# A change to a kernel

A Trainium2 kernel in raw Bass. Each change is traced through the code before it is run; then its result is given, and at the end why.

## The inputs

From the reference program:

~~~python
kernel_name = 'mk_gnn_preln_d4_gnn_r32_7301e0'
~~~

The reference program's inputs, by name, type and shape:

~~~text
x: float32 [3125, 128]
src: int32 [50000]
dst: int32 [50000]
edge_weight: float32 [50000]
L0_gnn_W: float32 [4, 128]
L0_gnn_a: float32 [4, 256]
L2_gnn_W1: float32 [8, 128, 64]
L2_gnn_a1: float32 [8, 128]
L2_gnn_W2: float32 [512, 128]
L2_gnn_a2: float32 [256]
L3_gnn_W1: float32 [128, 256]
L3_gnn_b1: float32 [256]
L3_gnn_g1: float32 [256]
L3_gnn_be1: float32 [256]
L3_gnn_W2: float32 [256, 256]
L3_gnn_b2: float32 [256]
L3_gnn_g2: float32 [256]
L3_gnn_be2: float32 [256]
L3_gnn_W3: float32 [256, 128]
L3_gnn_b3: float32 [128]
~~~

## The kernel

This version passes the check below. Parts that the changes do not touch are left out, as marked.

~~~python
from contextlib import ExitStack
import concourse.bass as bass
from concourse import mybir
F32 = mybir.dt.float32
F16 = mybir.dt.float16
BF16 = mybir.dt.bfloat16
I32 = mybir.dt.int32
ALU = mybir.AluOpType
ACT = mybir.ActivationFunctionType
AX = mybir.AxisListType
P = 128
N = 3125
D = 128
E = 50000
NB = -(-N // P)
# ... lines 16 to 24 left out
class Ctx:
    spent = []
    def __init__(self, nc, stack, stage):
        self.nc, self.stack, self.stage, self.sems = nc, stack, stage, []
# ... lines 29 to 31 left out
    def sb(self, name, shape, dt=F32):
        return self.stack.enter_context(self.nc.sbuf_tensor(f"{self.stage}_{name}", shape, dt))
    def ps(self, name, shape=(P, 512), dt=F32):
        return self.stack.enter_context(self.nc.psum_tensor(f"{self.stage}_{name}", list(shape), dt))
    by_gather = []
    def gather_sem(self, name):
        self.by_gather.append(self.sem(name))
# ... lines 39 to 41 left out
    def sem(self, name):
        self.sems.append(self.nc.alloc_semaphore(f"{self.stage}_{name}"))
# ... lines 44 to 54 left out
def prepare_edges(nc, src, dst, range_dram, K, h, gam, feat, sums, passed, rec_dram):
    with ExitStack() as stack:
# ... lines 57 to 107 left out
        def _(dve):
            done = [0]
            def step(ins):
                done[0] += 1
                ins.then_inc(v, 1)
                dve.wait_ge(v, done[0])
# ... lines 114 to 156 left out
            step(dve.tensor_tensor(last[:, :], last[:, :], span[:, :, 0], ALU.subtract))
# ... lines 158 to 201 left out
class Trail:
# ... lines 203 to 210 left out
    def advance(self, steps):
        self.settle()
        next(steps, None)
# ... lines 214 to 237 left out
def layer_norm(nc, K, h, stage, sums, passed, w, a_all, wa, w_dram, a_dram):
    with ExitStack() as stack:
        c = Ctx(nc, stack, stage)
        heads, _, F = w_dram.shape
        sq = c.sb("sq", [P, NB, D])
        product = c.sb("product", [P, heads, 2, F])
        mean, var, rstd = c.sb("mean", [P, NB]), c.sb("var", [P, NB]), c.sb("rstd", [P, NB])
# ... lines 245 to 249 left out
        def _(dve):
            step = Chain(dve, v)
            step(dve.tensor_reduce(mean[:, :], x[:, :, :], AX.X, ALU.add))
            step(dve.tensor_scalar(mean[:, :], mean[:, :], 1.0 / D, None, ALU.mult))
            step(dve.tensor_tensor(hd, x[:, :, :], mean[:, :].unsqueeze(2).to_broadcast([P, NB, D]), ALU.subtract))
            step(dve.tensor_tensor(sq[:, :, :], hd, hd, ALU.mult))
            step(dve.tensor_reduce(var[:, :], sq[:, :, :], AX.X, ALU.add))
            step(dve.tensor_scalar(var[:, :], var[:, :], 1.0 / D, 1e-5, ALU.mult, ALU.add))
# ... lines 258 to 272 left out
        def _(act):
# ... lines 274 to 276 left out
            act.activation(rstd[:, :], var[:, :], ACT.Sqrt).then_inc(a, 1)
HIGH_BITS = -4096
TANH_ONE = 7.99881172180175781
def halves(step, dve, a, high, low):
    step(dve.tensor_scalar(high.bitcast(I32), a.bitcast(I32), HIGH_BITS, None, ALU.bitwise_and))
    step(dve.tensor_tensor(low, a, high, ALU.subtract))
def product_error(step, dve, p, error, a2, b2, tmp):
    (ah, al), (bh, bl) = a2, b2
    step(dve.tensor_tensor(error, ah, bh, ALU.mult))
    step(dve.tensor_tensor(error, error, p, ALU.subtract))
# ... lines 287 to 289 left out
def add_product_once(step, dve, out, c, p, error, s, t, u):
    step(dve.tensor_tensor(s, p, c, ALU.add))
    step(dve.tensor_tensor(t, s, p, ALU.subtract))
    step(dve.tensor_tensor(u, s, t, ALU.subtract))
    step(dve.tensor_tensor(u, p, u, ALU.subtract))
    step(dve.tensor_tensor(t, c, t, ALU.subtract))
# ... lines 296 to 298 left out
class Division:
    GROUP = 5
    GROUPS = NB // GROUP
    def __init__(self, c, a, b, small, big):
        self.a, self.b = a, b
        self.inv, self.bh, self.bl = small
        self.q, self.qh, self.ql, self.m, self.high, self.low = big
# ... lines 306 to 309 left out
    def on_vector(self, step, dve):
# ... lines 311 to 313 left out
        def high_part(g):
# ... lines 315 to 317 left out
            for w in (bh, bl):
                step(dve.tensor_tensor(self.at(m, g), self.at(qh, g), wide(w, g), ALU.mult))
                step(dve.tensor_tensor(self.at(a, g), self.at(a, g), self.at(m, g), ALU.subtract))
        def low_part(g):
            for n, product in enumerate((self.high, self.low)):
                dve.wait_ge(self.lowered, 2 * g + n + 1)
                step(dve.tensor_tensor(self.at(a, g), self.at(a, g), self.at(product, g), ALU.subtract))
# ... lines 325 to 354 left out
def root_once(step, dve, root, v, cols):
    inv, rh, rl, e, m = (t[:, :] for t in cols)
    r, v = root[:, :], v[:, :]
    for last in (False, True):
        step(dve.tensor_scalar(r, r, 1e-30, None, ALU.max))
        step(dve.reciprocal(inv, r))
        halves(step, dve, r, rh, rl)
        step(dve.tensor_tensor(m, rh, rh, ALU.mult))
        step(dve.tensor_tensor(e, v, m, ALU.subtract))
        step(dve.scalar_tensor_tensor(m, rh, 2.0, rl, ALU.mult, ALU.mult))
        step(dve.tensor_tensor(e, e, m, ALU.subtract))
        step(dve.tensor_tensor(m, rl, rl, ALU.mult))
        step(dve.tensor_tensor(e, e, m, ALU.subtract))
        step(dve.scalar_tensor_tensor(m, e, 0.5, inv, ALU.mult, ALU.mult))
# ... lines 369 to 399 stand in the diff
        marks = []
        division = Division(c, h, root, cols[0:3], big)
        block = stack.enter_context(nc.Block())
# ... lines 403 to 415 stand in the diff
            step(dve.tensor_scalar(h, h, 0.0, None, ALU.max))
        if beside is not None:
            @block.gpsimd
            def _(pool):
# ... lines 420 to 426 stand in the diff
    heads = w_col.shape[1]
    LANES, RING, STRIPS = 8, 4, 7
    with ExitStack() as stack:
        c = Ctx(nc, stack, "once")
        ah, al = c.sb("ah", [P, heads, 2]), c.sb("al", [P, heads, 2])
        turned_h, hh = (c.sb(n, [P, NP])[:, :] for n in ("turned_h", "hh"))
        HALF = NP // 2
        part_banks = c.ps("part", (P, 4 * 512))
        part = part_banks[:, 0:HALF]
        rows = c.sb("rows", [P, 6 * NP])
        p_rows = rows[:, 0:4 * NP].rearrange("p (k s n) -> p k s n", k=2, s=2)
# ... lines 438 to 444 left out
        acc, s, t, u = (c.sb(n, [P, 2, NB, LANES])[:, :, :, :] for n in ("acc", "s", "t", "u"))
# ... lines 446 to 460 left out
        def _(pool):
            put_records(pool, K, table, PUT_BEFORE, ET, listed)
# ... lines 463 to 472 left out
            wait_landed(pool, listed, ET)
# ... lines 474 to 540 left out
        def _(dve):
            step = Chain(dve, v)
            def errors(k):
                dve.wait_ge(scaled, k + 1)
                for half in range(2):
                    at = slice(half * HALF, (half + 1) * HALF)
                    step(dve.tensor_scalar(part.bitcast(I32), hh[:, at].bitcast(I32), HIGH_BITS, None, ALU.bitwise_and))
                    for side in range(2):
# ... lines 549 to 553 left out
                        step(dve.scalar_tensor_tensor(es, part, ah[:, k, side:side + 1], p_rows[:, k % 2, side, at], ALU.mult, ALU.subtract))
                        step(dve.scalar_tensor_tensor(es, part, al[:, k, side:side + 1], es, ALU.mult, ALU.add))
                    step(dve.tensor_tensor(part, hh[:, at], part, ALU.subtract))
# ... lines 557 to 562 left out
            def sums(k):
                dve.wait_ge(taken, STRIPS * (4 * k + 5))
                step(dve.tensor_copy(acc, p[:, :, :, 0:LANES]))
                for i in range(1, D // LANES):
                    at = slice(i * LANES, (i + 1) * LANES)
                    add_product_once(step, dve, acc, acc, p[:, :, :, at], e[:, :, :, at], s, t, u)
                dve.sem_inc(added, 1)
                for w in (4, 2, 1):
                    two = acc[:, :, :, 0:2 * w].rearrange("p s b (l t) -> p s b l t", t=2)
# ... lines 572 to 574 left out
                    if w > 1:
                        step(dve.tensor_copy(acc[:, :, :, 0:w], s[:, :, :, 0:w]))
# ... lines 577 to 587 left out
                step(dve.tensor_tensor(out, h[:, at, :].unsqueeze(2).to_broadcast([P, RECORD_GROUP, heads, D]),
                                       w_bank.unsqueeze(1).to_broadcast([P, RECORD_GROUP, heads, D]), ALU.mult))
                dve.sem_inc(record_made, 1)
            step(dve.tensor_copy(ident16[:, :], K["ident"][:, :]))
            step(dve.tensor_copy(own[:, :, :], s_col[:, :, :]))
            for k in range(3):
                step(dve.tensor_copy(split[:, :, k, :], own[:, :, :]))
                if k < 2:
                    step(dve.tensor_tensor(own[:, :, :], own[:, :, :], split[:, :, k, :], ALU.subtract))
            dve.sem_inc(parted, 1)
            dve.memset(y_flat, 0.0)
# ... lines 599 to 605 stand in the diff
LOAD_ROWS = SLOT_ROWS // 4
GROUP_E = 8
GROUPS_E = 49
ROUND_MAGIC = 12582912.0
TOP_DEGREE = 4000.0
RECORD = 4 * (D + 1) + 4
RECORD_GROUP = 5
KEY_STEP = 4096.0
PARTS3 = 3 * NB
def read_edges(nc, src, dst, weight, low_dram, K):
    with ExitStack() as stack:
# ... lines 617 to 734 left out
def order_nodes(nc, K, row_dram):
    ON_DVE = 12
    with ExitStack() as stack:
# ... lines 738 to 762 left out
        gathered, based = c.sem("gathered"), c.sem("based")
        degree = K["carry"][:, GROUPS_E, :]
        marks = {}
# ... lines 766 to 781 left out
        def split_count(step, dve, out_r, out_k, a):
            step(dve.tensor_scalar(out_k, a, 1.0 / 2048, ROUND_MAGIC, ALU.mult, ALU.add))
            step(dve.tensor_scalar(out_k, out_k, -ROUND_MAGIC, 2048.0, ALU.add, ALU.mult))
            step(dve.tensor_tensor(out_r, a, out_k, ALU.subtract))
        @block.vector
        def _(dve):
# ... lines 788 to 793 left out
            step(dve.tensor_tensor(key[:, :], key[:, :], node[:, :], ALU.subtract))
            step(dve.tensor_scalar(low_key[:, :], key[:, :], -1.0, None, ALU.mult))
            marks["key"] = step.n
# ... lines 797 to 803 left out
            marks["turned"] = step.n
# ... lines 805 to 820 left out
            marks["hot"] = step.n
            dve.wait_ge(gathered, 1)
            step(dve.tensor_copy(deg_s[:, :], p_valued[:, 2 * NB:3 * NB]))
            step(dve.tensor_tensor(deg_s[:, :], deg_s[:, :], p_valued[:, 3 * NB:4 * NB], ALU.add))
            marks["deg_s"] = step.n
# ... lines 826 to 833 left out
            marks["most"] = step.n
# ... lines 835 to 848 left out
            step(dve.tensor_tensor(K["before"][:, :, 0:GROUP_E, :], K["before"][:, :, 0:GROUP_E, :],
                                   full.unsqueeze(2).to_broadcast([P, GROUPS_E, GROUP_E, NB]), ALU.add))
        @block.tensor
        def _(pe):
            pe.wait_ge(v, marks["key"])
            pe.transpose(p_turn[0:NB, 0:P], key[:, :], K["ident"][:, :]).then_inc(turned, 1)
            pe.wait_ge(v, marks["hot"])
# ... lines 856 to 858 left out
            last.then_inc(gathered, 1)
            pe.wait_ge(v, marks["deg_s"])
            pe.transpose(p_turn[0:NB, P:2 * P], deg_s[:, :], K["ident"][:, :]).then_inc(turned, 1)
            pe.wait_ge(shaped, 3)
            pe.wait_ge(v, marks["most"])
# ... lines 864 to 871 left out
        def _(sp):
            sp.wait_ge(v, marks["turned"])
# ... lines 874 to 884 left out
def wait_landed(eng, landed, count):
    for k in range(IN_FLIGHT):
        eng.wait_ge(landed[k], 16 * ((count - k + IN_FLIGHT - 1) // IN_FLIGHT))
def put_records(pool, K, table, first, end, listed):
    for t in range(first, end):
        lanes = min(P, E - t * P)
        pool.indirect_dma_start(table, bass.IndirectOffsetOnAxis(ap=K["place"][0:lanes, t:t + 1], axis=0),
                                K["record"][0:lanes, t, :], None).then_inc(listed[t % IN_FLIGHT], 16)
        K["spacing"].keep(pool)
def blank_table(nc, K, table):
    n_passes = nc.values_load(K["passes"][0:1, 0:1], min_val=1, max_val=MOST_PASSES)
    with nc.Fori(0, n_passes) as turn:
        with ExitStack() as stack:
            blanked = Ctx(nc, stack, "blank").sem("blanked")
            with nc.Block() as block:
                @block.sync
                def _(sp):
                    blank = K["zero"].bitcast(I32)[0:LOAD_ROWS, 0:2 * P]
                    sp.dma_start(slot_rows(table, turn), blank.unsqueeze(1).to_broadcast([LOAD_ROWS, 4, 2 * P])).then_inc(blanked, 16)
                    sp.wait_ge(blanked, 16)
# ... lines 905 to 910 stand in the diff
        ident16 = c.sb("ident16", [P, P], F16)
# ... lines 912 to 917 stand in the diff
        zeroed, gathered = c.sem("zeroed"), c.lanes("gathered")
        x = K["x"]
        block = stack.enter_context(nc.Block())
        tiles = GROUPS_E * GROUP_E
        def low_of(t):
            return K["low_wide"][:, t * P:(t + 1) * P]
        @block.gpsimd
        def _(pool):
            pool.memset(earlier[:, :, :], 0.0).then_inc(begun, 1)
            pool.wait_ge(begun, 1)
            pool.affine_select(out=earlier[:, :, :], in_=earlier[:, :, :], compare_op=ALU.is_ge, fill=-1.0,
                               base=-1, pattern=[[0, 4], [1, P]], channel_multiplier=-1).then_inc(begun, 1)
            pool.memset(x[:, NB - 1, :], 0.0).then_inc(zeroed, 1)
            pool.wait_ge(zeroed, 1)
            for b in range(NB):
                pool.indirect_dma_start(x[:, b, :], None, x_dram, bass.IndirectOffsetOnAxis(ap=K["order"][:, b:b + 1], axis=0),
                                        bounds_check=N - 1, oob_is_err=False).then_inc(gathered[b % IN_FLIGHT], 16)
                K["spacing"].keep(pool)
            wait_landed(pool, gathered, NB)
        @block.vector
# ... lines 938 to 944 stand in the diff
                step(dve.tensor_tensor(picked[:, g % 2, :, :, :], view, hot, ALU.mult))
                dve.sem_inc(taken, 1)
# ... lines 947 to 952 stand in the diff
                if q >= EQUAL:
                    pe.wait_ge(masked, q - EQUAL + 1)
                bank = p_equal[q % EQUAL]
                pe.matmul(bank[:, :], ident16[:, :], earlier[:, :, :].rearrange("p a b -> p (a b)"), start=True, stop=True)
                for i in range(4):
                    last = add_product(pe, bank[:, i * P:(i + 1) * P], low_of(4 * q + i), low_of(4 * q + i))
                last.then_inc(equal, 1)
            def look_up(q):
                g, half = q // 2, q % 2
                bank = p_found[g % FOUND]
                if half == 0:
# ... lines 964 to 1017 left out
def ball_points(nc, K, feat, h, gam):
    with ExitStack() as stack:
        c = Ctx(nc, stack, "ball")
        big = [c.sb(f"big{k}", [P, NB, D])[:, :, :] for k in range(6)]
        acc = c.sb("acc", [P, NB, 16])
        norm, th, s2 = c.sb("norm", [P, NB]), c.sb("th", [P, NB]), c.sb("s2", [P, NB])
        cols = [c.sb(f"col{k}", [P, NB]) for k in range(5)]
        v, a = c.sem("v"), c.sem("a")
        marks = []
        division = Division(c, h[:, :, :], norm, cols[0:3], big)
        block = stack.enter_context(nc.Block())
        def wide(t):
            return t[:, :].unsqueeze(2).to_broadcast([P, NB, D])
        @block.vector
        def _(dve):
            step = Chain(dve, v)
            step(dve.tensor_tensor(big[0], h[:, :, :], h[:, :, :], ALU.mult))
            sum_by_windows(step, dve, big[0], acc, s2)
            marks.append(step.n)
            dve.wait_ge(a, 1)
            root_once(step, dve, norm, s2, cols)
            step(dve.tensor_scalar(norm[:, :], norm[:, :], 1e-15, None, ALU.max))
            step(dve.tensor_scalar(cols[0][:, :], norm[:, :], 20.0, None, ALU.min))
            marks.append(step.n)
            dve.wait_ge(a, 3)
            near, e, m = cols[0][:, :], cols[1][:, :], cols[2][:, :]
            step(dve.tensor_scalar(e, e, 1.0, None, ALU.add))
            step(dve.reciprocal(e, e))
            step(dve.tensor_scalar(e, e, -2.0, 1.0, ALU.mult, ALU.add))
            step(dve.tensor_tensor(e, e, th[:, :], ALU.subtract))
            step(dve.scalar_tensor_tensor(m, near, 1.0, e, ALU.is_ge, ALU.mult))
            step(dve.tensor_tensor(th[:, :], th[:, :], m, ALU.add))
            step(dve.scalar_tensor_tensor(th[:, :], norm[:, :], TANH_ONE, th[:, :], ALU.is_ge, ALU.max))
            step(dve.tensor_tensor(h[:, :, :], h[:, :, :], wide(th), ALU.mult))
            division.on_vector(step, dve)
            step(dve.tensor_tensor(big[0], h[:, :, :], h[:, :, :], ALU.mult))
            sum_by_lanes(step, dve, big[0], acc, s2)
            step(dve.tensor_scalar(s2[:, :], s2[:, :], -1.0, 1.0, ALU.mult, ALU.add))
            step(dve.tensor_scalar(s2[:, :], s2[:, :], 1e-15, None, ALU.max))
            step(dve.reciprocal(gam[:, :], s2[:, :]))
            step(dve.tensor_scalar(gam[:, :], gam[:, :], 2.0, None, ALU.mult))
            step(dve.tensor_scalar(feat[:, :, 0, D], gam[:, :], -1.0, None, ALU.add))
        @block.scalar
        def _(act):
            act.wait_ge(v, marks[0])
            act.activation(norm[:, :], s2[:, :], ACT.Sqrt).then_inc(a, 1)
            act.wait_ge(v, marks[1])
            act.activation(th[:, :], norm[:, :], ACT.Tanh).then_inc(a, 1)
            act.activation(cols[1][:, :], cols[0][:, :], ACT.Exp, scale=2.0).then_inc(a, 1)
            division.on_scalar(act)
def blend_and_count(nc, c, table, rec_dram, ct_dram, K, passed, sums, turn):
    PART, PARTS_KEPT, LAG = 8, 13, 3
# ... lines 1070 to 1085 left out
    gathered = [c.gather_sem(f"gathered{k}") for k in range(PARTS_KEPT)]
# ... lines 1087 to 1100 left out
    with nc.Block() as block:
        @block.gpsimd
        def _(pool):
            pool.iota(when_i[:, :], [[1, SLOT_ROWS]], base=0, channel_multiplier=0).then_inc(counting, 1)
            pool.wait_ge(ready, 1)
            for t in range(SLOT_ROWS):
# ... lines 1107 to 1109 left out
                pool.indirect_dma_start(got[:, t % KEPT, :], None, rec_dram,
                                        bass.IndirectOffsetOnAxis(ap=slot[:, t:t + 1], axis=0)).then_inc(gathered[part % PARTS_KEPT], 16)
# ... lines 1112 to 1114 left out
        def _(dve):
# ... lines 1116 to 1135 left out
            def add_row(t):
                part = t // PART
                if t % PART == 0:
                    dve.wait_ge(gathered[part % PARTS_KEPT], 16 * PART * (part // PARTS_KEPT + 1))
# ... lines 1140 to 1211 left out
        def _(sp):
            sp.dma_start(raw[:, :, :], slot_rows(table, turn)).then_inc(loaded, 16)
# ... lines 1214 to 1218 left out
def add_midpoints(nc, K, sums):
    top = 1.0 - 1e-7
    with ExitStack() as stack:
        c = Ctx(nc, stack, "log")
        sq, pt = c.sb("sq", [P, NB, D]), c.sb("pt", [P, NB, D])
        cols = {n: c.sb(n, [P, NB]) for n in ("den", "sign", "n2", "norm", "u", "w", "t", "inv", "lg")}
# ... lines 1225 to 1230 left out
        def _(dve):
            step = Chain(dve, v)
            den, sign, n2, norm, u, w, t, inv, lg = (cols[n][:, :] for n in cols)
# ... lines 1234 to 1257 left out
            step(dve.tensor_scalar(norm, norm, 1e-15, None, ALU.max))
            two_artanh(norm)
            step(dve.tensor_scalar(t, lg, 0.25, None, ALU.mult))
            scalar_done()
            step(dve.reciprocal(inv, norm))
# ... lines 1263 to 1267 left out
            step(dve.tensor_scalar(norm, norm, 1e-15, None, ALU.max))
            two_artanh(norm)
            step(dve.reciprocal(inv, norm))
# ... lines 1271 to 1274 left out
        def _(act):
            n2, norm, u, t, lg = (cols[n][:, :] for n in ("n2", "norm", "u", "t", "lg"))
            for at, out, src, func in ((11, norm, n2, ACT.Sqrt), (17, lg, u, ACT.Ln), (18, t, t, ACT.Tanh),
                                       (23, norm, n2, ACT.Sqrt), (29, lg, u, ACT.Ln)):
                act.wait_ge(v, at)
                act.activation(out, src, func).then_inc(a, 1)
def second_layer(nc, K, src, dst, range_dram, table, rec_dram, ct_dram):
    with ExitStack() as stack:
# ... lines 1283 to 1285 left out
        layer_norm_once(nc, K, h[:, :, :], "norm1")
        gam = c.sb("gam", [P, NB])
        ball_points(nc, K, feat, h, gam)
        with ExitStack() as inner:
# ... lines 1290 to 1296 left out
            with nc.Fori(0, n_passes) as turn:
                with ExitStack() as s:
                    blend_and_count(nc, Ctx(nc, s, "blend"), table, rec_dram, ct_dram, K, passed, sums, turn)
                end_pass(nc)
        add_midpoints(nc, K, sums)
def exp_once(step, dve, t, scale, out, tmp):
# ... lines 1303 to 1305 left out
    yield
    step(dve.tensor_scalar(k, t, 1.44269504088896341, ROUND_MAGIC, ALU.mult, ALU.add))
    yield
    step(dve.tensor_scalar(k, k, -ROUND_MAGIC, None, ALU.add))
    yield
    step(dve.scalar_tensor_tensor(y, k, -0.693359375, t, ALU.mult, ALU.add))
    yield
    step(dve.scalar_tensor_tensor(y, k, 2.12194440e-4, y, ALU.mult, ALU.add))
    yield
    step(dve.tensor_tensor(z, y, y, ALU.mult))
    yield
    step(dve.tensor_scalar(p, y, 1.9875691500e-4, None, ALU.mult))
    yield
    for coef in (1.3981999507e-3, 8.3334519073e-3, 4.1665795894e-2, 1.6666665459e-1):
        step(dve.scalar_tensor_tensor(p, p, coef, y, ALU.add, ALU.mult))
        yield
    step(dve.tensor_scalar(p, p, 5.0000001201e-1, None, ALU.add))
    yield
    for whole, high, low in ((p, ph, pl), (z, zh, zl)):
        step(dve.tensor_scalar(high.bitcast(I32), whole.bitcast(I32), HIGH_BITS, None, ALU.bitwise_and))
        yield
        step(dve.tensor_tensor(low, whole, high, ALU.subtract))
        yield
    step(dve.tensor_tensor(p, p, z, ALU.mult))
    yield
    step(dve.tensor_tensor(e, ph, zh, ALU.mult))
    yield
    step(dve.tensor_tensor(e, e, p, ALU.subtract))
    yield
    for one, other in ((ph, zl), (pl, zh), (pl, zl)):
        step(dve.tensor_tensor(m, one, other, ALU.mult))
        yield
        step(dve.tensor_tensor(e, e, m, ALU.add))
        yield
    step(dve.tensor_tensor(s, p, y, ALU.add))
    yield
    step(dve.tensor_tensor(u, s, y, ALU.subtract))
    yield
    step(dve.tensor_tensor(u, p, u, ALU.subtract))
    yield
    step(dve.tensor_tensor(u, u, e, ALU.add))
    yield
    step(dve.tensor_tensor(s, s, u, ALU.add))
    yield
    step(dve.scalar_tensor_tensor(m.bitcast(I32), k, 127.0, scale, ALU.add, ALU.mult))
    yield
    step(dve.scalar_tensor_tensor(out, s, 1.0, m, ALU.add, ALU.mult))
def spread_parts(nc, K, stage, own_col, out):
    count = own_col.shape[1]
    with ExitStack() as stack:
        c = Ctx(nc, stack, stage)
# ... lines 1357 to 1363 left out
        def _(dve):
# ... lines 1365 to 1367 left out
            for k in range(3):
                step(dve.tensor_copy(parts[:, :, k, :], own[:, :, :]))
                if k < 2:
                    step(dve.tensor_tensor(own[:, :, :], own[:, :, :], parts[:, :, k, :], ALU.subtract))
# ... lines 1372 to 1394 left out
def slot_rows(table, turn):
    rows = table.rearrange("(r l) w -> r (l w)", l=P)
    return rows[bass.ds(turn * SLOT_ROWS, SLOT_ROWS), :].rearrange("(q r) x -> r q x", q=4)
def sum_neighbours(nc, c, table, rec_dram, K, s_rows, passed, y, turn):
    PART, HELD = 8, 8
# ... lines 1400 to 1424 left out
    gathered = [c.gather_sem(f"gathered{k}") for k in range(HELD)]
    when, here = got[:, HELD * PART - 1, 0:SLOT_ROWS], got[0:PARTS3, HELD * PART - 2, :].bitcast(BF16)[:, 0:SLOT_ROWS]
    when_i, counting = slot, c.sem("counting")
    def wait_gathered(eng, part):
        eng.wait_ge(gathered[part % HELD], (part // HELD + 1) * 16 * PART)
    def rows_of(part):
        return slice(part % HELD * PART, (part % HELD + 1) * PART)
    with nc.Block() as block:
        @block.sync
        def _(sp):
            sp.dma_start(raw[:, :, :], slot_rows(table, turn)).then_inc(loaded, 16)
        @block.gpsimd
        def _(pool):
            pool.iota(when_i[:, :], [[1, SLOT_ROWS]], base=0, channel_multiplier=0).then_inc(counting, 1)
            pool.wait_ge(ready, 1)
            for part in range(first_part[SETS]):
                if part == HELD - 1:
                    pool.wait_ge(turned, 3)
                for t in range(part * PART, (part + 1) * PART):
                    if t >= HELD * PART:
                        pool.wait_ge(added, t - HELD * PART + 1)
                    pool.indirect_dma_start(got[:, t % (HELD * PART), :], None, rec_dram,
                                            bass.IndirectOffsetOnAxis(ap=slot[:, t:t + 1], axis=0)).then_inc(gathered[part % HELD], 16)
# ... lines 1448 to 1463 left out
        def _(dve):
# ... lines 1465 to 1482 left out
            def weigh(n):
# ... lines 1484 to 1486 left out
                for part in range(first_part[n], first_part[n + 1]):
# ... lines 1488 to 1491 left out
                    yield
                trail(dve.scalar_tensor_tensor(l, l, 0.2, l, ALU.mult, ALU.max))
                yield
                yield from exp_once(trail, dve, l, live[:, at].unsqueeze(1).to_broadcast([P, heads, rows]), weights[n % 2][:, :, 0:rows], tmp)
                yield
# ... lines 1497 to 1537 left out
def finish_once(nc, K, y):
    heads = 4
    with ExitStack() as stack:
# ... lines 1541 to 1556 left out
        def _(dve):
# ... lines 1558 to 1563 left out
            def subtract_high(k):
                for part in (bh, bl):
                    step(dve.tensor_tensor(m, qh, wide(part, k), ALU.mult))
                    step(dve.tensor_tensor(head(k), head(k), m, ALU.subtract))
            def subtract_low(k):
                for n, product in enumerate((low_high, low_low)):
                    dve.wait_ge(products, 2 * k + n + 1)
                    step(dve.tensor_tensor(head(k), head(k), product, ALU.subtract))
# ... lines 1572 to 1657 left out
            lift(2)
            lift_last()
def first_layer(nc, K, table, listed, rec_dram, w_dram, a_dram):
    heads = w_dram.shape[0]
    with ExitStack() as stack:
        c = Ctx(nc, stack, "first")
        passed = c.sb("passed", [P, 1])
        s_rows = c.sb("s_rows", [PARTS3, heads, P], BF16)
        y = c.sb("y", [P, NB, heads, D + 1])
        with ExitStack() as inner:
            ci = Ctx(nc, inner, "scored")
# ... lines 1669 to 1675 stand in the diff
                def _(sp):
                    sp.dma_start(w_all[:, :, 0:D], broadcast(w_dram)).then_inc(kept, 16)
                    sp.dma_start(w_col[:, :], w_dram.rearrange("h f -> f h"), allow_slow_non_contiguous=True).then_inc(kept, 16)
                    sp.dma_start(a_col[:, :, :], a_dram.rearrange("h (t f) -> f h t", t=2), allow_slow_non_contiguous=True).then_inc(kept, 16)
                    sp.wait_ge(kept, 48)
            scores_once(nc, K, h, w_all, w_col, a_col, s_col, d_col, s_rows, y, passed, table, listed, rec_dram)
        end_layer(nc)
        n_passes = nc.values_load(K["passes"][0:1, 0:1], min_val=1, max_val=MOST_PASSES)
        with nc.Fori(0, n_passes) as turn:
            with ExitStack() as s:
                sum_neighbours(nc, Ctx(nc, s, "sum"), table, rec_dram, K, s_rows, passed, y, turn)
            end_pass(nc)
        finish_once(nc, K, y)
def sort_edges(nc, K, stack, src, dst, weight, low_dram, row_dram, x_dram, table, listed):
    tiles = GROUPS_E * GROUP_E
    kept = Ctx(nc, stack, "edges")
    K.update(record=kept.sb("record", [P, 4 * P, 2], I32), place=kept.sb("place", [P, tiles], I32),
             order=kept.sb("order", [P, NB], I32), reach=kept.sb("reach", [P, NB]), ends=kept.sb("ends", [PARTS3, 2]),
             passes=kept.sb("passes", [1, 1], I32), reach_rows=kept.sb("reach_rows", [PARTS3, P], BF16),
             number=kept.sb("number", [PARTS3, 1], BF16))
    with ExitStack() as inner:
        ci = Ctx(nc, inner, "sort")
        K.update(hi=ci.sb("hi", [P, 4 * P], F16), low=ci.sb("low", [P, 4 * P], F16), low_wide=ci.sb("low_wide", [P, tiles * P], F16),
                 block=ci.sb("block", [P, tiles, NB], F16), iota_p=ci.sb("iota_p", [P, 1]),
                 carry=ci.sb("carry", [P, GROUPS_E + 1, NB]), before=ci.sb("before", [P, GROUPS_E, GROUP_E + 1, NB], F16),
                 home=ci.sb("home", [P, GROUPS_E, 2, NB], F16))
# ... lines 1702 to 1705 left out
        blank_table(nc, K, table)
# ... lines 1707 to 1709 left out
def project_heads(nc, K, h, w, wa, rows, s_col, s_rows, rec_dram, h_dram):
    _, heads, F = w.shape
    WIDTH = heads * (F + 1)
    with ExitStack() as stack:
# ... lines 1714 to 1775 left out
        def _(dve):
# ... lines 1777 to 1784 left out
            for k in range(3):
                step(dve.tensor_copy(split[:, :, k, :], own[:, :, :]))
                if k < 2:
                    step(dve.tensor_tensor(own[:, :, :], own[:, :, :], split[:, :, k, :], ALU.subtract))
# ... lines 1789 to 1791 left out
def attend_rows(nc, c, table, rec_dram, ct_dram, cs_dram, K, s_rows, passed, own, y, turn):
    heads, F1 = y.shape[2], y.shape[3]
    WIDTH = heads * F1
    BUFS, ROWS = 3, 13
# ... lines 1796 to 1821 left out
    gathered = [c.gather_sem(f"gathered{k}") for k in range(BUFS)]
    with nc.Block() as block:
        @block.sync
        def _(sp):
            sp.dma_start(raw[:, :, :], slot_rows(table, turn)).then_inc(loaded, 16)
# ... lines 1827 to 1841 left out
        def _(pool):
            pool.iota(when_i[:, :], [[1, SLOT_ROWS]], base=0, channel_multiplier=0).then_inc(counting, 1)
            pool.wait_ge(ready, 1)
            for n in range(SETS):
                buf = n % BUFS
                for r in range(ROWS):
# ... lines 1848 to 1850 left out
                    pool.indirect_dma_start(got[:, buf, r, :], None, rec_dram,
                                            bass.IndirectOffsetOnAxis(ap=slot[:, t:t + 1], axis=0)).then_inc(gathered[buf], 16)
# ... lines 1853 to 1889 left out
        def _(dve):
# ... lines 1891 to 1911 left out
            def leak(n):
                buf, at = n % BUFS, slice(n * ROWS, (n + 1) * ROWS)
                dve.wait_ge(gathered[buf], (n // BUFS + 1) * 16 * ROWS)
# ... lines 1915 to 1956 left out
            step(dve.tensor_copy(K["out_deg"][:, :], degrees[:, 0:NB]))
            step(dve.tensor_copy(in_deg[:, :], degrees[:, NB:2 * NB]))
            inverse_degree(step, dve, K["inv_in"], in_deg)
# ... lines 1960 to 2096 left out
def attend_last(nc, K, h_dram, back_dram, row3_dram, ct_dram):
# ... lines 2098 to 2100 left out
    with ExitStack() as stack:
# ... lines 2102 to 2107 left out
        acc = [[c.ps(f"acc{s}{b}") for b in range(3)] for s in range(2)]
# ... lines 2109 to 2141 left out
        def _(pe):
# ... lines 2143 to 2150 left out
            for n, (m, j) in enumerate(units):
                banks = acc[m % 2]
# ... lines 2153 to 2200 left out
        def _(dve):
            step = Chain(dve, v)
            step(dve.tensor_scalar(none[:, :], K["out_deg"][:, :], 0.5, None, ALU.is_lt))
# ... lines 2204 to 2211 left out
            def mean(i):
                m, b, at, count = pieces[i]
                bank = acc[m % 2][b][:, 0:count * (D + 1)].rearrange("p (c f) -> p c f", f=D + 1)
# ... lines 2215 to 2228 left out
            for n, (m, j) in enumerate(units):
# ... lines 2230 to 2237 left out
                if m >= 1 and TRAIL <= j < TRAIL + 3:
                    mean(3 * (m - 1) + j - TRAIL)
# ... lines 2240 to 2242 left out
            mean(last)
            mean(last + 1)
            add(last)
            mean(last + 2)
            add(last + 1)
            add(last + 2)
def third_layer(nc, K, table, rec_dram, h_dram, back_dram, row3_dram, ct_dram, cs_dram, w1_dram, a1_dram, w2_dram, a2_dram):
    heads, _, F = w1_dram.shape
    width = heads * (F + 1)
    with ExitStack() as stack:
        c = Ctx(nc, stack, "third")
        with ExitStack() as inner:
# ... lines 2255 to 2266 left out
            with nc.Fori(0, n_passes) as turn:
                with ExitStack() as s:
                    attend_rows(nc, Ctx(nc, s, "heads"), table, rec_dram, ct_dram, cs_dram, K, s_rows, passed, own, y, turn)
# ... lines 2270 to 2292 left out
def fourth_layer(nc, K, ct_dram, cs_dram, row_dram, p_dram, out_dram):
    RING = 10
    TAIL = N - (NB - 1) * P
    with ExitStack() as stack:
# ... lines 2297 to 2305 left out
        mean, var, root = c.sb("mean", [P, NB]), c.sb("var", [P, NB]), c.sb("root", [P, NB])
# ... lines 2307 to 2311 left out
        stats, moments = c.sb("stats", [P, 4, 7, 6]), c.sb("moments", [P, 4, 2])
# ... lines 2313 to 2370 left out
        def _(pe):
# ... lines 2372 to 2440 left out
            for g in range(STRIPS):
                both.setdefault(min(4 * g + 2, NB - 1), []).append((4, g))
# ... lines 2443 to 2475 left out
        def _(act):
# ... lines 2477 to 2492 left out
            def take_root(k):
                act.wait_ge(measured, k + 1)
                act.activation(rstd[:, k:k + 1], moments[:, k, 1:2], ACT.Sqrt).then_inc(rooted, 1)
            for g in range(STRIPS):
                at, n = strip_blocks(g)
                act.wait_ge(squared, g + 1)
                act.activation(root[:, at:at + n], var[:, at:at + n], ACT.Sqrt).then_inc(rooted, 1)
# ... lines 2500 to 2531 left out
        def _(dve):
# ... lines 2533 to 2535 left out
            def low_part(s, g):
# ... lines 2537 to 2539 left out
                step(dve.tensor_tensor(z2[s % 2][:, at:at + count, 1, :], whole[:, n % 2, 0:count * P].rearrange("p (b f) -> p b f", f=P),
                                       z2[s % 2][:, at:at + count, 0, :], ALU.subtract))
                dve.sem_inc(split, 1)
            def take_turns(turns):
                for i, (s, g) in enumerate(turns):
# ... lines 2545 to 2550 left out
                    else:
                        step(dve.tensor_tensor(out.rearrange("p (b f) -> p b f", f=P), turn_bank[:, 0:count * P].rearrange("p (b f) -> p b f", f=P),
                                               wide_of(K["inv_in"][:, at:at + count], count), ALU.mult))
# ... lines 2554 to 2567 left out
            def measure(use, rows, k):
# ... lines 2569 to 2571 left out
                step(dve.bn_aggr(moments[:, k, :], stats[:, k, :, :].rearrange("p a b -> p (a b)")))
                step(dve.tensor_scalar(moments[:, k, 1:2], moments[:, k, 1:2], 1e-5, None, ALU.add))
# ... lines 2574 to 2577 left out
            def normalise(o):
                measure(f"hidden{o}", two[o], o)
                invert_root(o)
                for m, at, w in strips():
                    step(dve.tensor_scalar(two[o][:, at:at + w], two[o][:, at:at + w], moments[:, o, 0:1], rstd[:, o:o + 1], ALU.subtract, ALU.mult))
# ... lines 2583 to 2586 left out
            inverse_degree(step, dve, inv, K["out_deg"])
# ... lines 2588 to 2591 left out
            for g in range(STRIPS):
                at, n = strip_blocks(g)
                xg, hg, sg = x[:, at:at + n, :], h[:, 0:n, :], sq[:, 0:n, :]
                step(dve.tensor_reduce(mean[:, at:at + n], xg, AX.X, ALU.add))
                step(dve.tensor_scalar(mean[:, at:at + n], mean[:, at:at + n], 1.0 / D, None, ALU.mult))
                step(dve.tensor_tensor(hg, xg, wide_of(mean[:, at:at + n], n), ALU.subtract))
                step(dve.tensor_tensor(sg, hg, hg, ALU.mult))
                step(dve.tensor_reduce(var[:, at:at + n], sg, AX.X, ALU.add))
                step(dve.tensor_scalar(var[:, at:at + n], var[:, at:at + n], 1.0 / D, 1e-5, ALU.mult, ALU.add))
                dve.sem_inc(squared, 1)
                dve.wait_ge(rooted, g + 1)
                step(dve.reciprocal(root[:, at:at + n], root[:, at:at + n]))
                step(dve.tensor_tensor(hg, hg, wide_of(root[:, at:at + n], n), ALU.mult))
                step(dve.tensor_scalar(hg, hg, 0.0, None, ALU.max))
                step(dve.tensor_scalar(z2[0][:, at:at + n, 0, :], hg, SPLIT, None, ALU.mult))
                step(dve.scalar_tensor_tensor(z2[0][:, at:at + n, 1, :], hg, SPLIT, z2[0][:, at:at + n, 0, :], ALU.mult, ALU.subtract))
# ... lines 2608 to 2636 left out
            for o in range(2):
                invert_root(2 + o)
                step(dve.tensor_tensor(gain[:, o:o + 1], rstd[:, 2 + o:3 + o], g2[:, o:o + 1], ALU.mult))
                step(dve.tensor_tensor(offset[:, o:o + 1], moments[:, 2 + o, 0:1], gain[:, o:o + 1], ALU.mult))
                step(dve.tensor_tensor(offset[:, o:o + 1], be2[:, o:o + 1], offset[:, o:o + 1], ALU.subtract))
# ... lines 2642 to 2673 left out
def gnn_kernel(nc, x, src, dst, edge_weight, l0_w, l0_a, l2_w1, l2_a1, l2_w2, l2_a2, w1, b1, g1, be1, w2, b2, g2, be2, w3, b3, out):
    def scratch(name, size, dt):
        return nc.dram_tensor(name, [size], dt).ap()
    ct, cs = scratch("ct", NP * NP, F16), scratch("cs", NP * NP, F16)
    inv_row = scratch("inv_row", NP, F32)
    ranges = scratch("ranges", 512, I32)
    rec = nc.dram_tensor("rec", [NP, RECORD], F32).ap()
    rec1 = nc.dram_tensor("rec1", [NP, D + 1], F32).ap()
    table = nc.dram_tensor("table", [MOST_PASSES * SLOTS, 2], I32).ap()
    h2 = nc.dram_tensor("h2", [NP, D], F32).ap()
    back = nc.dram_tensor("back", [NP, 2 * D], F32).ap()
    row3 = nc.dram_tensor("row3", [NP, D + 3], F32).ap()
    rec2 = nc.dram_tensor("rec2", [NP, 8 * (D // 2 + 1) + 8], F32).ap()
    low, key = scratch("low", 4 * P * P, F16), scratch("key", NP, F32)
    with ExitStack() as stack:
# ... lines 2689 to 2694 stand in the diff
            listed = kept.lanes("listed")
            K["spacing"] = Spacing(kept.sb("pause", [P, 4])[:, :], kept.sem("paused"))
            sort_edges(nc, K, inner, src, dst, edge_weight, low, key, x, table, listed)
            end_layer(nc)
            first_layer(nc, K, table, listed, rec, l0_w, l0_a)
            second_layer(nc, K, src, dst, ranges, table, rec1, ct)
            end_layer(nc)
            third_layer(nc, K, table, rec2, h2, back, row3, ct, cs, l2_w1, l2_a1, l2_w2, l2_a2)
        end_layer(nc)
        fourth_layer(nc, K, ct, cs, inv_row, {"W1": w1, "b1": b1, "g1": g1, "be1": be1, "W2": w2, "b2": b2,
                                              "g2": g2, "be2": be2, "W3": w3, "b3": b3}, out)
# ... lines 2706 to 2708 left out
def kernel(**inputs):
# ... lines 2710 to 2714 left out
    for name in _INS:
# ... lines 2716 to 2719 left out
        args.append(nc.dram_tensor(f"in_{name}_dram", a.shape, mybir.dt.from_np(a.dtype), kind="ExternalInput").ap())
    args.append(nc.dram_tensor("out_0_dram", (N, D), F32, kind="ExternalOutput").ap())
# ... lines 2722 to 2724 left out
~~~

## The check

Each version is built for the chip and then run in the instruction-level simulator with its race detector on. The run must end, and the outputs must be finite and agree with the reference within bounds. A version can fail by a data race, a semaphore race, a deadlock, NaN or inf, wrong values, a read of memory that it has not written, or a refusal by the build. The simulator fills memory that was never written with NaN and refuses most reads of bytes that still belong to an earlier tile. The race detector takes semaphore waits and drains, with what follows from them, as order. Queue order serves between TensorE's matmuls and transposes, except in the row-tile case below; on another engine it does not order a compute instruction's write after an earlier compute instruction's read, whatever the distance. It also counts as data races, when nothing orders them, two engines on one PSUM bank and 32-partition quadrant, reads included; two matmuls from different row tiles of one tiling mode into one bank and quadrant; and two Pool instructions in which different Q7 cores both read or both write the same 16 partitions, the cores being counted from each operand's start partition. A wait on an engine's compute instruction covers its earlier compute instructions. Most reads of SBUF or PSUM bytes last written under another tensor's name are refused, padding included.

## Change 1, to the kernel above

~~~diff
--- before.py
+++ after.py
@@ -369,31 +369,53 @@
         step(dve.tensor_tensor(r, r, m, ALU.add))
 def sum_by_lanes(step, dve, a, acc, out):
     step(dve.tensor_tensor(acc[:, :, :], a[:, :, 0:16], a[:, :, 16:32], ALU.add))
+    yield
     for k in range(2, 8):
         step(dve.tensor_tensor(acc[:, :, :], acc[:, :, :], a[:, :, 16 * k:16 * k + 16], ALU.add))
+        yield
     for w in (8, 4):
         four = acc[:, :, 0:2 * w].rearrange("p b (u t l) -> p b u t l", t=2, l=4)
         for u in range(w // 4):
             step(dve.tensor_tensor(acc[:, :, 4 * u:4 * u + 4], four[:, :, u, 0, :], four[:, :, u, 1, :], ALU.add))
+            yield
     step(dve.tensor_tensor(acc[:, :, 0:1], acc[:, :, 0:1], acc[:, :, 1:2], ALU.add))
+    yield
     step(dve.tensor_tensor(acc[:, :, 2:3], acc[:, :, 2:3], acc[:, :, 3:4], ALU.add))
+    yield
     step(dve.tensor_tensor(out[:, :].unsqueeze(2), acc[:, :, 0:1], acc[:, :, 2:3], ALU.add))
+    yield
 def sum_by_windows(step, dve, a, acc, out):
     win = a.rearrange("p b (w s) -> p b w s", s=32)
     four = acc[:, :, 0:4]
     step(dve.tensor_tensor(four, win[:, :, :, 0], win[:, :, :, 1], ALU.add))
+    yield
     for s in range(2, 32):
         step(dve.tensor_tensor(four, four, win[:, :, :, s], ALU.add))
+        yield
     o = out[:, :].unsqueeze(2)
     step(dve.tensor_tensor(o, acc[:, :, 0:1], acc[:, :, 1:2], ALU.add))
+    yield
     for w in (2, 3):
         step(dve.tensor_tensor(o, o, acc[:, :, w:w + 1], ALU.add))
-def layer_norm_once(nc, K, h, stage, beside=None):
+        yield
+def centre_and_square(step, dve, x, mean, var, h, squares, acc):
+    for _ in sum_by_lanes(step, dve, x, acc, mean):
+        yield
+    step(dve.tensor_scalar(mean[:, :], mean[:, :], 1.0 / D, None, ALU.mult))
+    step(dve.tensor_tensor(h, x, mean[:, :].unsqueeze(2).to_broadcast([P, NB, D]), ALU.subtract))
+    yield
+    step(dve.tensor_tensor(squares, h, h, ALU.mult))
+    yield
+    for _ in sum_by_windows(step, dve, squares, acc, var):
+        yield
+    step(dve.tensor_scalar(var[:, :], var[:, :], 1.0 / D, 1e-5, ALU.mult, ALU.add))
+def layer_norm_once(nc, K, h, stage, beside=None, moments=None):
     with ExitStack() as stack:
         c = Ctx(nc, stack, stage)
         big = [c.sb(f"big{k}", [P, NB, D])[:, :, :] for k in range(6)]
         acc = c.sb("acc", [P, NB, 16])
-        mean, var, root = c.sb("mean", [P, NB]), c.sb("var", [P, NB]), c.sb("root", [P, NB])
+        mean, var = moments or (c.sb("mean", [P, NB]), c.sb("var", [P, NB]))
+        root = c.sb("root", [P, NB])
         cols = [c.sb(f"col{k}", [P, NB]) for k in range(5)]
         v, a = c.sem("v"), c.sem("a")
         x = K["x"]
@@ -403,13 +425,12 @@
         @block.vector
         def _(dve):
             step = Chain(dve, v)
-            sum_by_lanes(step, dve, x[:, :, :], acc, mean)
-            step(dve.tensor_scalar(mean[:, :], mean[:, :], 1.0 / D, None, ALU.mult))
-            step(dve.tensor_tensor(h, x[:, :, :], mean[:, :].unsqueeze(2).to_broadcast([P, NB, D]), ALU.subtract))
-            step(dve.tensor_tensor(big[0], h, h, ALU.mult))
-            sum_by_windows(step, dve, big[0], acc, var)
-            step(dve.tensor_scalar(var[:, :], var[:, :], 1.0 / D, 1e-5, ALU.mult, ALU.add))
-            marks.append(step.n)
+            if moments is None:
+                for _ in centre_and_square(step, dve, x[:, :, :], mean, var, h, big[0], acc):
+                    pass
+                marks.append(step.n)
+            else:
+                step(dve.tensor_tensor(h, x[:, :, :], mean[:, :].unsqueeze(2).to_broadcast([P, NB, D]), ALU.subtract))
             dve.wait_ge(a, 1)
             root_once(step, dve, root, var, cols)
             division.on_vector(step, dve)
@@ -420,7 +441,8 @@
                 beside(pool)
         @block.scalar
         def _(act):
-            act.wait_ge(v, marks[0])
+            if moments is None:
+                act.wait_ge(v, marks[0])
             act.activation(root[:, :], var[:, :], ACT.Sqrt).then_inc(a, 1)
             division.on_scalar(act)
 def scores_once(nc, K, h, w_all, w_col, a_col, s_col, d_col, s_rows, y, passed, table, listed, rec_dram):
@@ -599,7 +621,7 @@
             dve.wait_ge(spread, 1)
             step(dve.tensor_copy(s_rows[:, :, :], s_bank[0:PARTS3, 0:heads * P].rearrange("q (k l) -> q k l", l=P)))
 IN_FLIGHT = 4
-PUT_BEFORE = 66
+PUT_BEFORE = 50
 SLOT_ROWS = 416
 SLOTS = SLOT_ROWS * P
 MOST_PASSES = -(-(E + ET) // SLOT_ROWS)
@@ -905,6 +927,7 @@
         end_pass(nc)
 def place_edges(nc, K, x_dram):
     EQUAL, FOUND = 3, 3
+    FIRST_NORM, NORM_STEPS = 23, 2
     with ExitStack() as stack:
         c = Ctx(nc, stack, "place")
         earlier = c.sb("earlier", [P, 4, P], F16)
@@ -912,6 +935,7 @@
         same = c.sb("same", [P, EQUAL, 4, P], F16)
         picked = c.sb("picked", [P, 2, GROUP_E, 2, NB])
         place = c.sb("place", [P, 2, GROUP_E, 2])
+        centred, squares, acc = c.sb("centred", [P, NB, D]), c.sb("squares", [P, NB, D]), c.sb("acc", [P, NB, 16])
         p_equal = [c.ps(f"p_equal{k}") for k in range(EQUAL)]
         p_found = [c.ps(f"p_found{k}") for k in range(FOUND)]
         begun, v, equal, masked, found, taken = (c.sem(n) for n in ("begun", "v", "equal", "masked", "found", "taken"))
@@ -938,7 +962,14 @@
         def _(dve):
             step = Chain(dve, v)
             step(dve.tensor_copy(ident16[:, :], K["ident"][:, :]))
+            mean, var = K["moments"]
+            norm = centre_and_square(step, dve, x[:, :, :], mean, var, centred[:, :, :], squares[:, :, :], acc)
             for g in range(GROUPS_E):
+                if g == FIRST_NORM:
+                    wait_landed(dve, gathered, NB)
+                if g >= FIRST_NORM:
+                    for _ in range(NORM_STEPS):
+                        next(norm, None)
                 dve.wait_ge(found, g + 1)
                 hot = K["block"][:, g * GROUP_E:(g + 1) * GROUP_E, :].unsqueeze(2).to_broadcast([P, GROUP_E, 2, NB])
                 view = p_found[g % FOUND][:, 0:GROUP_E * 2 * NB].rearrange("p (t a b) -> p t a b", a=2, b=NB)
@@ -947,6 +978,8 @@
                 step(dve.tensor_reduce(place[:, g % 2, :, :], picked[:, g % 2, :, :, :], AX.X, ALU.add))
                 step(dve.scalar_tensor_tensor(K["place"][:, g * GROUP_E:(g + 1) * GROUP_E], place[:, g % 2, :, 0], float(P),
                                               place[:, g % 2, :, 1], ALU.mult, ALU.add))
+            for _ in norm:
+                pass
         @block.tensor
         def _(pe):
             def compare(q):
@@ -1669,7 +1702,7 @@
             s_col, d_col = ci.sb("s_col", [P, heads, NB]), ci.sb("d_col", [P, heads, NB])
             h = ci.sb("h", [P, NB, D])[:, :, :]
             w_all, w_col, a_col = ci.sb("w_all", [P, heads, D + 1]), ci.sb("w_col", [P, heads]), ci.sb("a_col", [P, heads, 2])
-            layer_norm_once(nc, K, h, "norm0", beside=lambda pool: put_records(pool, K, table, 0, PUT_BEFORE, listed))
+            layer_norm_once(nc, K, h, "norm0", lambda pool: put_records(pool, K, table, 0, PUT_BEFORE, listed), K["moments"])
             kept = ci.sem("kept")
             with nc.Block() as block:
                 @block.sync
@@ -2689,6 +2722,7 @@
         c = Ctx(nc, stack, "kept")
         K = {"x": c.sb("x", [P, NB, D]), "pad": c.sb("pad", [P, NB]), "zero": c.sb("zero", [P, 512], BF16),
              "ident": c.sb("ident", [P, P]), "out_deg": c.sb("out_deg", [P, NB]), "inv_in": c.sb("inv_in", [P, NB])}
+        K["moments"] = (K["out_deg"], K["inv_in"])
         load_nodes(nc, K, x)
         with ExitStack() as inner:
             kept = Ctx(nc, inner, "table")
~~~

### Trace

1. Hunks in order.
 - `sum_by_lanes` and `sum_by_windows` gain `yield` after each instruction. `centre_and_square` is new. `layer_norm_once` takes `moments`.
 - The vector body of `layer_norm_once` runs the generator, or with `moments` only the subtraction. The scalar body skips `act.wait_ge(v, marks[0])` with `moments`.
 - `PUT_BEFORE` goes from 66 to 50.
 - `place_edges` gains `FIRST_NORM, NORM_STEPS = 23, 2` and the tiles `centred`, `squares`, `acc`. Its vector loop interleaves the norm, with a wait on `gathered`, and drains it after the loop.
 - `first_layer` passes `K["moments"]`, which is `(K["out_deg"], K["inv_in"])`, [P, NB] each.

2. Space while `place_edges` is open, in bytes per partition, rounded to 32.
 - Kept: x 12800, pad 128, zero 1024, ident 512, out_deg 128, inv_in 128, pause 32, together 14752.
 - Edges: record 4096, place 1568, order 128, reach 128, ends 32, passes 32, reach_rows 256, number 32, together 6272.
 - Sort: hi 1024, low 1024, low_wide 392*128*2 = 100352, block 19616, iota_p 32, carry 5024, before 22080, home 4928, together 154080.
 - Place: earlier 1024, ident16 256, same 3072, picked 3200, place 128, centred 12800, squares 12800, acc 1600, together 34880.
 - The sum is 209984. The Trainium skill's SBUF page gives 224 KiB less 16 KiB of descriptor scratch, which is 212992. About 3008 bytes stay free, so on the printed allocations the version fits. Lines 1702 to 1705 are left out; nothing printed shows another allocation alive there.

3. The generator's length in `place_edges`. `sum_by_lanes` yields 1 + 6 + (2 + 1) + 3 = 13 times. The subtraction and the square add 2. `sum_by_windows` yields 1 + 30 + 1 + 2 = 34 times. The total is 49. Groups 23 to 48 are 26 trips with 2 `next` calls each, 52 calls. The 50th runs the last `tensor_scalar` on `var`, and later calls return None. The trailing `for _ in norm` then finds nothing left. No norm instruction is lost here.

4. Is x complete before group 23 reads it? Pool issues `pool.memset(x[:, NB - 1, :], 0.0).then_inc(zeroed, 1)`, waits, and then issues 25 gathers over four lanes. `wait_landed(dve, gathered, NB)` waits for 16*7 = 112 on lane 0 and 16*6 = 96 on lanes 1 to 3. Those are the full increments, and the DMA page says only the full count means the data has landed. The memset is ordered before them by Pool's own wait. Reads of x are therefore ordered.

5. Can that wait deadlock? The printed Pool body waits on `begun` and `zeroed` before its gathers, both met by its own instructions, and on its own lanes. No Vector increment is needed for them. The Vector engine may stall at g = 23 and PE may stop for `taken`, but the gathers still land. It closes.

6. Vector neighbours in the place loop. Each new instruction goes through `step`, the `Chain` on `v`, and the next one reads only after the previous has been waited for. New operands are fp32 SBUF tiles whose starts all lie at partition 0, so they are legal on that engine. `centred`, `squares` and `acc` are each written before being read: the first lane sum writes `acc`, the subtraction writes `centred`, the product writes `squares`. The mean is written by the lane sum before it is scaled. Any wait on `v` in lines 964 to 1017 is not visible; the printed handshakes use `found`, `taken`, `masked` and `equal`.

7. Are the moments still valid in `norm0`? `out_deg` and `inv_in` are the same kept tensors, under the same names, written at the end of `place_edges`. The printed rewrites of them come in the third layer, for example `step(dve.tensor_copy(K["out_deg"][:, :], degrees[:, 0:NB]))`. In `layer_norm_once`, ACT reads `var` without a wait inside this block, but the producing block has ended in an earlier stage. Vector then waits on `a` before `root_once`. `h` is written by the remaining subtraction. `big[0]` loses its squares, but `division` receives it as `q` and the squares had no later reader than the window sum. The body of `on_vector` is partly left out.

8. `PUT_BEFORE` 50. `norm0` puts records 0 to 49 and the `scores_once` Pool body puts 50 to ET-1, using the same constant at both ends. The lane is `t % IN_FLIGHT` in both, and `wait_landed(pool, listed, ET)` counts all of them. The totals do not change.

9. Every caller of the two functions that became generators. `centre_and_square` iterates both, and its two callers drain it: `layer_norm_once` with `for _ in ...: pass`, and `place_edges` as in step 3. The other calls are in `ball_points`, which no hunk touches:
 `sum_by_windows(step, dve, big[0], acc, s2)` and later `sum_by_lanes(step, dve, big[0], acc, s2)`.
 Do these still emit instructions? A function whose body contains `yield` runs none of that body when called; the call gives back a generator object, and here it is dropped. Neither statement emits anything, and Python raises no error.

10. Following that through `ball_points`. The first product into `big[0]` makes `step.n` 1, then the window sum emits nothing, so `marks.append(step.n)` records 1 instead of 35. ACT executes `act.wait_ge(v, marks[0])`, passes at 1, and runs `act.activation(norm[:, :], s2[:, :], ACT.Sqrt)`. `s2` comes from `c.sb("s2", [P, NB])` under stage "ball". Its only intended earlier writer was the final `out` of `sum_by_windows`; the later writes to `s2` come after `dve.wait_ge(a, 1)`. So the square root reads bytes that nothing has written under that name. They are either never written, and hold NaN, or were last written under an earlier stage's tensor, which the check refuses.

11. Does a hang or a race come before it? The semaphore counts stay consistent, since `marks` take `step.n` as emitted: ACT's wait for 1 is met, and `a` reaches 1 after that read. No earlier fault was found in the sort, place or first-layer code printed. The second call is also empty, so the later `step(dve.tensor_scalar(s2[:, :], s2[:, :], -1.0, 1.0, ...))` would read the same unwritten `s2`, but it comes after.

12. Weighing. The place-stage interleaving holds up, with its tight space total just inside the limit. The fault that is certain on every schedule is in `second_layer`: `ball_points` still calls the new generators as plain functions, so `s2` is never produced, and ACT's Sqrt is the first reader. The forecast is a refused read of unwritten or stale bytes of `s2`; NaN spreading onward is the lesser alternative label for the same read.

Verdict before the run: it reads memory that it has not written, or goes out of bounds (chance of passing: 3 in 100).

### Result

The version read memory that it had not written, or went out of bounds.

~~~text
RuntimeError: Attempt to read data for sbuf tensor ball_s2 (id: 171) accessed memory that's potentially conflicting with
  - norm1_col0 (line 33, 
~~~

## Trying a fix

Steps 9 and 10 found this fault. The tensor `ball_s2` (id: 171) is the unwritten `s2` that the Sqrt in `ball_points` reads. `norm1_col0` (line 33) is the earlier stage's tensor whose bytes lie there. The message is cut after that. Both calls in `ball_points` must be drained.

~~~diff
--- before.py
+++ after.py
@@ -1066,5 +1066,6 @@
             step = Chain(dve, v)
             step(dve.tensor_tensor(big[0], h[:, :, :], h[:, :, :], ALU.mult))
-            sum_by_windows(step, dve, big[0], acc, s2)
+            for _ in sum_by_windows(step, dve, big[0], acc, s2):
+                pass
             marks.append(step.n)
             dve.wait_ge(a, 1)
@@ -1085,5 +1086,6 @@
             division.on_vector(step, dve)
             step(dve.tensor_tensor(big[0], h[:, :, :], h[:, :, :], ALU.mult))
-            sum_by_lanes(step, dve, big[0], acc, s2)
+            for _ in sum_by_lanes(step, dve, big[0], acc, s2):
+                pass
             step(dve.tensor_scalar(s2[:, :], s2[:, :], -1.0, 1.0, ALU.mult, ALU.add))
             step(dve.tensor_scalar(s2[:, :], s2[:, :], 1e-15, None, ALU.max))
~~~

Draining the window sum emits its 34 instructions before `marks.append(step.n)`, which records 35 again, so ACT reads a written `s2`. The lane sum emits its 13 before `s2` is turned into `gam`. No tile or semaphore is added. The remaining risk is a plain call in a left-out line, or a fault of the interleaved norm that the early stop hid, such as a left-out use of `out_deg` or `inv_in`; both look unlikely. Chance of passing: 88 in 100.

The patched version passed the check.

The pass confirms the cause: with both calls drained, the reads of `s2` are allowed and the values agree. The patch cures the fault, adds no order beyond the steps' own and gives up no part of the change. The second hunk was not tested alone. The two left-out risks that the forecast named did not show in this check; the patched version was not run on a chip.

## Why change 1 failed

The deciding rule is Python's, seen in the code: calling a function whose body contains `yield` runs none of that body. The check adds its own rule, that most reads of SBUF or PSUM bytes last written under another tensor's name are refused. Before the change both sums were plain functions, so the bare calls emitted every instruction and `marks[0]` stood after the window sum's last write of `s2`.

A chip would be harmed: the code computes the norms and `gam` without either sum, from leftover bytes (not run).

The trace in hindsight. The forecast of the trace was right. Step 9 decided it, by following every printed caller of the two changed functions, and step 10 carried it to the first reader. Recounted and found to hold: 13 + 2 + 34 = 49 yields, 26 * 2 = 52 calls, 209984 bytes, lane waits of 112 and 96, and 35 against 1 for `marks[0]`.

Step 10 left open whether the bytes were never written or an earlier stage's; the message settles that they were an earlier stage's. It does not name the reading instruction; the Sqrt is likely, since Vector's later reads wait for `a`. Step 2 rested on the unseen lines 1702 to 1705 and on an assumed rounding to 32 bytes; step 6 could not see lines 964 to 1017, and step 7 part of `on_vector`. The patched version keeps the place-stage norm and passes, so none of these hid a fault that the check finds. It also drains the second call, the one of step 11.

To carry over. When a change adds `yield` to a helper that emits instructions, look up every call of that helper, inside and outside the diff, and check that each generator is run to its end; a bare call emits nothing and raises no error.
